# A change to a kernel

A Trainium2 kernel in raw Bass. Each change is traced through the code before it is run; then its result is given, and at the end why.

## The inputs

From the reference program:

~~~python
kernel_name = 'mk_xattn_ffn_d2_seqx_r4_3b4068'
~~~

The reference program's inputs, by name, type and shape:

~~~text
x: float32 [4, 512, 512]
ctx_1024: float32 [4, 512, 256]
fside_BxSx2_0: float32 [4, 512, 2]
L0_xattn_in_proj_w: float32 [512, 256]
L0_xattn_conv_w: float32 [512, 4]
L0_xattn_conv_b: float32 [512]
L0_xattn_x_proj_w: float32 [48, 512]
L0_xattn_dt_proj_w: float32 [512, 16]
L0_xattn_dt_proj_b: float32 [512]
L0_xattn_A_log: float32 [512, 16]
L0_xattn_D: float32 [512]
L0_ffn_weight: float32 [512, 512]
L0_ffn_scale: float32 [512]
L0_ffn_expert_masks: float32 [32, 512, 512]
L0_ffn_router_w: float32 [32, 512]
L1_xattn_Wq: float32 [512, 512]
L1_xattn_Wkv: float32 [256, 1024]
L1_xattn_Wout: float32 [512, 512]
L1_xattn_bout: float32 [512]
L1_ffn_gate_up_packed: int32 [2816, 64]
L1_ffn_gate_up_scales: float16 [4, 2816]
L1_ffn_down_packed: int32 [512, 176]
L1_ffn_down_scales: float16 [11, 512]
~~~

## The kernel

This version passes the check below. Parts that the changes do not touch are left out, as marked.

~~~python
import math
from contextlib import ExitStack
import concourse.bass as bass
from concourse import mybir
F32 = mybir.dt.float32
F16 = mybir.dt.float16
I32 = mybir.dt.int32
U32 = mybir.dt.uint32
ALU = mybir.AluOpType
ACT = mybir.ActivationFunctionType
AX = mybir.AxisListType
P = 128
B, S, D = 4, 512, 512
NT = S // P
TILES = B * NT
DT = D // P
LN_EPS = 1e-5
class Tally:
    def __init__(self, eng, sem):
        self.eng, self.sem, self.n = eng, sem, 0
    def mark(self, ins):
        ins.then_inc(self.sem, 1)
        self.n += 1
        return self.n
    def wait(self, n=None):
        self.eng.wait_ge(self.sem, self.n if n is None else n)
    def link(self, ins):
        self.mark(ins)
        self.wait()
class Space:
    def __init__(self, nc, ctx, tag):
        self.nc, self.ctx, self.tag, self.sems = nc, ctx, tag, []
    def sb(self, name, shape, dt=F32):
        return self.ctx.enter_context(self.nc.sbuf_tensor(f"{self.tag}_{name}", shape, dt))
    def ps(self, name, shape, dt=F32):
        return self.ctx.enter_context(self.nc.psum_tensor(f"{self.tag}_{name}", shape, dt))
    def sem(self, name):
        s = self.ctx.enter_context(self.nc.semaphore(f"{self.tag}_{name}"))
        self.sems.append(s)
        return s
# ... lines 41 to 44 left out
def layernorm_stats(nc, dve, chain, x_tiles, stats, mv):
    for t, x in enumerate(x_tiles):
        chain.mark(nc.vector.bn_stats(stats[:, t, :], x))
    chain.wait()
    for t in range(len(x_tiles)):
        chain.mark(nc.vector.bn_aggr(mv[:, t, :], stats[:, t, :]))
    chain.wait()
def stage_ssm(nc, X, ident, scratch, ins):
    DC, CK = 4, 2
# ... lines 54 to 63 left out
    with ExitStack() as ctx:
        sp_ = Space(nc, ctx, "ssm")
        sb, ps, sem = sp_.sb, sp_.ps, sp_.sem
# ... lines 67 to 83 left out
        stats = sb("stats", [P, TILES, 6])
        mv = sb("mv", [P, TILES, 2])
        rstd = sb("rstd", [P, TILES, 1])
# ... lines 87 to 94 left out
        ctx_in = [sem(f"ctx_in{i}") for i in range(B)]
# ... lines 96 to 102 left out
        mv_done, rooted, ln_done, bc_out, dA_done, dBu_done = (sem(n) for n in (
# ... lines 104 to 106 left out
        h_done, summed, y_done, turned, own, added = (sem(n) for n in (
# ... lines 108 to 124 left out
        with nc.Block() as block:
# ... lines 126 to 217 left out
            def _(act):
                def gate_u(nb, e):
                    if nb == 0:
                        act.wait_ge(conv_done, e + 1)
                        src = acc[:, e, :]
                    else:
                        act.wait_ge(inproj, DT * nb + e + 1)
                        src = psI[:, e % 2, :]
# ... lines 226 to 302 left out
            def _(pool):
# ... lines 304 to 313 left out
                def project(g):
                    pool.wait_ge(h_done, W * (g + 1))
                    if g >= RC:
                        pool.wait_ge(summed, W * (g - RC + 1))
                    nc.gpsimd.tensor_tensor(hC[:, 1, g % RC, :], dBu[:, g % RB, 1, :], BC[:, g % RING, 1, :], ALU.mult).then_inc(hC_done[1], 1)
# ... lines 319 to 331 left out
            def _(dve):
# ... lines 333 to 356 left out
                def project(g, w):
                    dve.wait_ge(h_done, W * g + w + 1)
                    if g >= RC:
                        dve.wait_ge(summed, W * (g - RC) + w + 1)
                    nc.vector.tensor_tensor(hC[:, w, g % RC, :], dA[:, (W * g + w) % RA, :], BC[:, g % RING, 1, :],
                                            ALU.mult).then_inc(hC_both if w else hC_done[0], 1)
# ... lines 363 to 438 left out
def stage_experts(nc, X, ident, ident16, scratch, row_sems, ins):
# ... lines 440 to 443 left out
    NW, NS, SLOTS = 22, 4, 4
    SPARE = NW - TILES
    rows, results = scratch
    sent, returned, mask_in = row_sems
    with ExitStack() as ctx:
        sp_ = Space(nc, ctx, "moe")
        sb, ps, sem = sp_.sb, sp_.ps, sp_.sem
# ... lines 451 to 478 left out
        stats = sb("stats", [P, TILES, 6])
        mv = sb("mv", [P, TILES, 2])
        rstd = sb("rstd", [P, TILES, 1])
        g = sb("g", [P, 2])
        psO = ps("psO", [P, SLOTS, D])
# ... lines 484 to 486 left out
        psT = psO[:, 0:2]
# ... lines 488 to 491 left out
        xT = spare[:, 0:2 * DT * S].rearrange("p (w c s) -> p w c s", w=2, c=DT)
# ... lines 493 to 502 left out
        loaded, tern_in, consts, mv_done, rooted, xn_done, hi_done, lo_done = (sem(n) for n in (
            "loaded", "tern_in", "consts", "mv_done", "rooted", "xn_done", "hi_done", "lo_done"))
        turned, xT_done, logits, lgT_done, gathered, less_done, exp_done, own = (sem(n) for n in (
            "turned", "xT_done", "logits", "lgT_done", "gathered", "less_done", "exp_done", "own"))
        cum, ranked, pos_done, tables, parts, evac, zeroed = (sem(n) for n in (
# ... lines 508 to 515 left out
        with nc.Block() as block:
# ... lines 517 to 613 left out
            def _(dve):
# ... lines 615 to 671 left out
                dve.wait_ge(consts, 10 + DT)
# ... lines 673 to 677 left out
                chain.wait()
                nc.vector.tensor_tensor_scan(CUM[:], keep[:], OH[:], 0.0, ALU.mult, ALU.add).then_inc(cum, 1)
# ... lines 680 to 682 left out
                nc.vector.reciprocal(XP[:, :, D + 1], den[:]).then_inc(pos_done, 1)
# ... lines 684 to 703 left out
                nc.vector.tensor_tensor(SI[:], Ef[:], Sf[:], ALU.subtract).then_inc(tables, 1)
# ... lines 705 to 720 left out
                for t in range(TILES):
                    dve.wait_ge(got[t // NT], 16)
                    nc.vector.tensor_tensor(X[:, t, :], X[:, t, :], XP[:, t, 0:D], ALU.add).then_inc(added, 1)
            @block.tensor
            def _(pe):
                def turn(t):
                    pe.wait_ge(xn_done, t + 1)
                    if t >= 2:
                        pe.wait_ge(xT_done, t - 1)
                    for c in range(DT):
                        mm = nc.tensor.transpose(psT[:, t % 2, c * P:(c + 1) * P], XP[:, t, c * P:(c + 1) * P], ident[:])
                    mm.then_inc(turned, 1)
                def score(b):
                    pe.wait_ge(xT_done, NT * (b + 1))
# ... lines 735 to 744 left out
                def turn_rows(t):
                    pe.wait_ge(lo_done, t + 1)
                    if t >= 2:
                        pe.wait_ge(evac, t - 1)
                    for h in range(2):
                        for c in range(DT):
                            mm = nc.tensor.transpose(psX[:, t % 2, h * DT + c, :], XH[:, t % 2, h, c * P:(c + 1) * P], ident16[:])
                    mm.then_inc(parts, 1)
# ... lines 753 to 769 left out
                pe.wait_ge(loaded, 32)
                pe.wait_ge(consts, 10 + DT)
# ... lines 772 to 783 left out
                turn_rows(0)
                turn_rows(1)
                for k in range(STEPS):
                    product(k)
                    if k + 2 < TILES:
                        turn_rows(k + 2)
        sp_.clear()
def stage_attention(nc, X, ident, ident16, ins):
    H, HD = 32, 16
    CK = 2
# ... lines 794 to 799 stand in the diff
    with ExitStack() as ctx:
        a_ = Space(nc, ctx, "att")
        sb = a_.sb
        Wq = sb("Wq", [P, DT, D])
        Wkv = sb("Wkv", [P, CK, 2 * D])
# ... lines 805 to 826 stand in the diff
            turns_f = c_.sb("turns_f", [P, 2, TILES, FQ])
            pos_in, loaded, consts, own, mv_done, rooted, ang_done, sin_done = (c_.sem(n) for n in (
                "pos_in", "loaded", "consts", "own", "mv_done", "rooted", "ang_done", "sin_done"))
            with nc.Block() as block:
# ... lines 831 to 860 stand in the diff
                                                       freq[:].rearrange("p (a f) -> p a f", f=HALF).unsqueeze(1).broadcast_to([P, TILES, AXES, HALF]), ALU.mult))
                    chain.link(nc.vector.tensor_scalar(ang[:, 0], ang[:, 1], PI / 2, None, ALU.add))
# ... lines 863 to 996 stand in the diff
                s_ = Space(nc, ctx2, f"soft_{run}")
                NP_ = 4
                Pr = s_.sb("Pr", [P, NP_, 2, S])
                mx = s_.sb("mx", [P, 3, NT, G])
                nm = s_.sb("nm", [P, 3, NT, 2 * G], F16)
                nmT = s_.sb("nmT", [2 * G, 3, S], F16)
                OT = s_.sb("OT", [P, S])
                rec = s_.sb("rec", [P, NT, G])
                psT = s_.ps("psT", [P, 2, 2, S])
                psS = s_.ps("psS", [P, 2, S])
                psO = s_.ps("psO", [P, S])
                psM = s_.ps("psM", [P, S])
                scored, maxed, nm_done, nm_turned, nmT_done, st_done, exp_done, av_done, ot_done, o_turned, o_done, own = (
# ... lines 1010 to 1015 stand in the diff
                with nc.Block() as block:
                    @block.tensor
                    def _(pe):
                        def project_out(k):
                            t, c = divmod(k, DT)
                            if t < NT:
                                if c == 0 and t >= 2:
                                    pe.wait_ge(xT_done, t - 1)
                                mm = nc.tensor.transpose(psT[:, 0, t % 2, c * P:(c + 1) * P], heads[:, t, c * P:(c + 1) * P], ident[:])
                                if c == DT - 1:
                                    mm.then_inc(turned, 1)
                            if t >= 1:
                                if c == 0:
                                    pe.wait_ge(xT_done, t)
                                    if t >= 3:
                                        pe.wait_ge(added, t - 2)
                                mm = nc.tensor.matmul(psT[:, 1, (t - 1) % 2, :], xT[:, c, (t - 1) * P:t * P], Wout[:, c, :],
                                                      start=(c == 0), stop=(c == DT - 1))
                                if c == DT - 1:
                                    mm.then_inc(proj, 1)
                        if b is None:
                            for k in range(CHUNKS):
                                project_out(k)
                            return
                        def score(g, j, qt):
                            i = (g * G + j) * NT + qt
                            k = -(-i * CHUNKS // SLOTS)
                            if ob is not None and k < CHUNKS and k * SLOTS // CHUNKS == i:
# ... lines 1044 to 1050 stand in the diff
                            if g >= LAG + 1:
                                pe.wait_ge(o_done, g - LAG)
                            elif g >= 1:
                                pe.wait_ge(nmT_done, g)
                            v = psM[:, 0:S // 2].bitcast(F16)
                            for qt in range(NT):
                                mm = nc.tensor.transpose(v[0:2 * G, qt * P:(qt + 1) * P], nm[:, g % 3, qt, :], ident16[:])
                            mm.then_inc(nm_turned, 1)
                        def key_scores(g, kt, pair):
                            i = (g * NT + kt) * 2 + pair
                            if kt == 0 and pair == 0:
                                pe.wait_ge(rows_in[g % 3], 32 * (g // 3 + 1))
                            if ob is not None and i == 0:
                                pe.wait_ge(xT_done, NT)
                            if ob is not None and i == 1:
                                pe.wait_ge(added, NT)
                            if i >= 2:
# ... lines 1068 to 1074 stand in the diff
                            pe.wait_ge(exp_done, i + 2)
# ... lines 1076 to 1082 stand in the diff
                            pe.wait_ge(ot_done, g + 1)
                            if g + LAG < NG:
                                pe.wait_ge(nmT_done, g + LAG + 1)
                            else:
                                pe.wait_ge(o_done, g)
                            for qt in range(NT):
                                mm = nc.tensor.transpose(psM[:, qt * P:(qt + 1) * P], OT[:, qt * P:(qt + 1) * P], ident[:])
                            mm.then_inc(o_turned, 1)
                        for g in range(-LAG, NG + 1):
                            ahead, here = g + LAG < NG, 0 <= g < NG
                            for kt in range(NT):
# ... lines 1094 to 1114 left out
                    def _(dve):
                        chain = Tally(dve, own)
                        def add_projection(t):
                            dve.wait_ge(biased, t + 1)
                            dve.wait_ge(proj, t + 1)
                            nc.vector.tensor_tensor(X4[:, ob, t, :], X4[:, ob, t, :], psT[:, 1, t % 2, :], ALU.add).then_inc(added, 1)
# ... lines 1121 to 1124 left out
                        def keep_results(g):
                            dve.wait_ge(av_done, NT * (g + 1))
                            if g >= 1:
                                dve.wait_ge(o_turned, g)
                            nc.vector.tensor_copy(OT[:], psO[:]).then_inc(ot_done, 1)
                        def normalise(g):
                            dve.wait_ge(o_turned, g + 1)
                            o = psM[:].rearrange("p (q h d) -> p q h d", q=NT, h=G)
                            chain.link(nc.vector.reciprocal(rec[:], o[:, :, :, HD]))
                            if ob is not None and g == 0:
# ... lines 1135 to 1140 stand in the diff
                                if m < NG:
                                    i = m * G * NT + n
                                    j, qt = i // NT % G, i % NT
                                    dve.wait_ge(scored, i + 1)
                                    nc.vector.tensor_reduce(mx[:, m % 3, qt, j:j + 1], psS[:, i % 2, :], AX.X, ALU.max).then_inc(maxed, 1)
                                if ob is not None:
                                    for t in range(NT):
                                        if m * G * NT + n == min(SLOTS - 1, ((t + 2) * DT - 1) * SLOTS // CHUNKS + 2):
                                            add_projection(t)
                                if g >= 1 and n == 4:
# ... lines 1151 to 1156 stand in the diff
                                    dve.wait_ge(nm_turned, m - 2)
                                chain.link(nc.vector.tensor_scalar(nm[:, m % 3, :, 0:G], mx[:, m % 3], -1.0, None, ALU.mult))
                                nc.vector.scalar_tensor_tensor(out=nm[:, m % 3, :, G:], in0=mx[:, m % 3], scalar=-1.0, in1=nm[:, m % 3, :, 0:G],
                                                               op0=ALU.mult, op1=ALU.subtract).then_inc(nm_done, 1)
                    @block.scalar
                    def _(act):
                        def keep_turned(t):
                            act.wait_ge(turned, t + 1)
                            nc.scalar.activation(xT[:, :, t * P:(t + 1) * P], psT[:, 0, t % 2, :].rearrange("p (c k) -> p c k", c=DT),
                                                 ACT.Copy).then_inc(xT_done, 1)
# ... lines 1167 to 1170 left out
                        def send_maxima(g):
# ... lines 1172 to 1174 left out
                            nc.scalar.activation(nmT[:, g % 3, :], psM[:, 0:S // 2].bitcast(F16)[0:2 * G, :], ACT.Copy).then_inc(nmT_done, 1)
                        for g in range(-LAG, NG):
                            if ob is not None and g < 0:
                                for t in range((g + LAG) * NT // LAG, (g + LAG + 1) * NT // LAG):
                                    keep_turned(t)
                            for n in range(2 * NT):
                                if g >= 0:
                                    i = g * NT * 2 + n
                                    act.wait_ge(st_done, i + 1)
                                    if i >= NP_:
                                        act.wait_ge(av_done, (i - NP_) // 2 + 1)
# ... lines 1186 to 1191 stand in the diff
                            nc.gpsimd.tensor_tensor(X4[:, ob, t, :], X4[:, ob, t, :], bout[:], ALU.add).then_inc(biased, 1)
                    @block.sync
                    def _(sp):
                        for g in range(NG if b is not None else 0):
                            sp.wait_ge(nmT_done, g + 1)
                            for w in range(2):
                                sp.dma_start(QT[HW + w:HW + w + 1, G * g:G * g + G, :], nmT[G * w:G * w + G, g % 3, :]).then_inc(rows_in[g % 3], 16)
# ... lines 1199 to 1207 stand in the diff
    INNER = JT * P
    GU = 2 * INNER
    PER = 8
    EPS = 1e-6
    with ExitStack() as ctx:
        m_ = Space(nc, ctx, "mlp")
        sb = m_.sb
        Vgu = sb("Vgu", [P, DT, GU], F16)
        Wd = sb("Wd", [P, JT, D])
        s_gu16 = sb("s_gu16", [P, 2 * JT, DT], F16)
# ... lines 1218 to 1220 left out
        mv = sb("mv", [P, TILES, 2])
        rstd = sb("rstd", [P, TILES, 1])
# ... lines 1223 to 1225 left out
        psQ = m_.ps("psQ", [P, DT, S])
# ... lines 1227 to 1229 left out
        xn_done, turned, xh_done, xl_done = (m_.sem(n) for n in ("xn_done", "turned", "xh_done", "xl_done"))
# ... lines 1231 to 1234 left out
        def normalise(nb):
            for t in range(NT):
                nc.vector.tensor_scalar(xb[:, t, :], X4[:, nb, t, :], mv4[:, nb, t, 0:1], rstd4[:, nb, t, :], ALU.subtract, ALU.mult).then_inc(xn_done, 1)
        def turn(pe):
            for t in range(NT):
                pe.wait_ge(xn_done, t + 1)
                for c in range(DT):
                    mm = nc.tensor.transpose(psQ[:, t, c * P:(c + 1) * P], xb[:, t, c * P:(c + 1) * P], ident[:])
                mm.then_inc(turned, 1)
        def high_parts(act):
            for t in range(NT):
                act.wait_ge(turned, t + 1)
                nc.scalar.activation(xh[:, :, t * P:(t + 1) * P], psQ[:, t, :].rearrange("p (c k) -> p c k", c=DT), ACT.Copy).then_inc(xh_done, 1)
        def low_parts(dve):
            for t in range(NT):
                dve.wait_ge(xh_done, t + 1)
                cols = slice(t * P, (t + 1) * P)
                nc.vector.tensor_tensor(xl[:, :, cols], psQ[:, t, :].rearrange("p (c k) -> p c k", c=DT), xh[:, :, cols],
                                        ALU.subtract).then_inc(xl_done, 1)
        with ExitStack() as ctx2:
            d_ = Space(nc, ctx2, "deq")
            words = d_.sb("words", [P, DT, GU], I32)
            stats = d_.sb("stats", [P, TILES, 6])
            t1 = [d_.sb(f"t1{i}", [P, GU], I32) for i in range(2)]
            t2 = d_.sb("t2", [P, GU], I32)
            consts, own, vals, freed = d_.sem("consts"), d_.sem("own"), d_.sem("vals"), d_.sem("freed")
            chunk_in = [d_.sem(f"chunk_in{i}") for i in range(DT)]
            down_in, scales_in, stat_own, mv_done, rooted = (d_.sem(n) for n in ("down_in", "scales_in", "stat_own", "mv_done", "rooted"))
            with nc.Block() as block:
                @block.sync
                def _(sp):
                    for g in range(DT):
                        for k in range(PER):
                            sp.dma_start(words[k:P:PER, g, :], ins["gate_upT"][g * 16:(g + 1) * 16, :]).then_inc(chunk_in[g], 16)
                @block.scalar
                def _(act):
                    for k in range(PER):
                        act.dma_start(Wd[k:P:PER].bitcast(I32), ins["downT"].rearrange("(g j) o -> j g o", j=P // PER)).then_inc(down_in, 16)
                    act.dma_start(s_d[:].rearrange("p g o -> p (g o)"), ins["down_scales"].rearrange("g o -> (g o)").partition_broadcast(P)).then_inc(down_in, 16)
                    act.dma_start(s_gu16[:], ins["gate_up_scalesT"].rearrange("(j p) g -> p j g", p=P)).then_inc(scales_in, 16)
                    act.wait_ge(mv_done, 1)
                    nc.scalar.activation(rstd[:], mv[:, :, 1:2], ACT.Sqrt).then_inc(rooted, 1)
                    high_parts(act)
                    for g in range(DT):
                        act.wait_ge(vals, g + 1)
                        half = t1[g % 2][:].bitcast(F16).rearrange("p (o w) -> p o w", w=2)[:, :, 0]
                        nc.scalar.activation(Vgu[:, g, :], half, ACT.Copy, scale=2.0 ** 14).then_inc(freed, 1)
# ... lines 1282 to 1285 left out
                def _(pool):
                    nc.gpsimd.iota(shift[:, 0:1], [[0, 1]], base=0, channel_multiplier=4).then_inc(consts, 1)
                @block.vector
                def _(dve):
                    chain = Tally(dve, own)
                    dve.wait_ge(consts, 1)
# ... lines 1292 to 1296 left out
                    nc.vector.tensor_scalar(mv[:, :, 1:2], mv[:, :, 1:2], LN_EPS, None, ALU.add).then_inc(mv_done, 1)
                    dve.wait_ge(rooted, 1)
# ... lines 1299 to 1311 left out
        first = sb("first", [P, 2, S])
# ... lines 1313 to 1320 left out
        grp, ev_a, ev_v, summed, silu_done, h_done, down = (
            m_.sem(n) for n in ("grp", "ev_a", "ev_v", "summed",
                                "silu_done", "h_done", "down"))
        wd_done = m_.sem("wd_done")
        squared, ms_done, root2, added, own = (m_.sem(n) for n in ("squared", "ms_done", "root2", "added", "own"))
        def run(b, nb, pb):
# ... lines 1327 to 1486 left out
def program(nc, ins, out):
    with ExitStack() as ctx:
        X = ctx.enter_context(nc.sbuf_tensor("X", [P, TILES, D], F32))
        ident = ctx.enter_context(nc.sbuf_tensor("ident", [P, P], F32))
        ident16 = ctx.enter_context(nc.sbuf_tensor("ident16", [P, P], F16))
# ... lines 1492 to 1498 left out
        results = nc.dram_tensor("results", (B * S, D), F32).ap()
# ... lines 1500 to 1509 left out
def kernel(**inputs):
# ... lines 1511 to 1515 left out
    ins = {name[3:]: nc.dram_tensor(name, a.shape, mybir.dt.from_np(a.dtype), kind="ExternalInput").ap() for name, a in arrays.items()}
# ... lines 1517 to 1519 left out
~~~

## The check

Each version is built for the chip and then run in the instruction-level simulator with its race detector on. The run must end, and the outputs must be finite and agree with the reference within bounds. A version can fail by a data race, a semaphore race, a deadlock, NaN or inf, wrong values, a read of memory that it has not written, or a refusal by the build. The simulator fills memory that was never written with NaN and refuses most reads of bytes that still belong to an earlier tile.

## Change 1, to the kernel above

~~~diff
--- before.py
+++ after.py
@@ -794,6 +794,8 @@
     AXES, HALF = 2, HD // 4
     FQ = AXES * HALF
     HW = 4 * HD
+    HK = HW + 2
+    HV = HD + 1
     G, NG = 4, H // 4
     SCALE = HD ** -0.5
     PI = math.pi
@@ -805,22 +807,23 @@
         Wout = sb("Wout", [P, DT, D])
         bout = sb("bout", [P, D])
         freq = sb("freq", [P, FQ])
-        ctxT = sb("ctxT", [P, CK, S])
+        ctxT = sb("ctxT", [P, B, CK, S])
         heads = sb("heads", [P, NT, D])
         xT = sb("xT", [P, DT, S])
         mv = sb("mv", [P, TILES, 2])
         rstd = sb("rstd", [P, TILES, 1])
         table = sb("table", [P, 2, 2, TILES, FQ])
-        QS = [sb("QS", [P, H, P], F16), sb("KS", [P, H, P], F16)]
-        rot = sb("rot", [P, D])
-        t_cos = sb("t_cos", [P, D])
-        t_sin = sb("t_sin", [P, D])
-        V = sb("V", [P, NT, H, 32])
+        parts16 = sb("parts16", [P, 2, H, HW], F16)
+        rot = sb("rot", [P, 2, D])
+        t_cos = sb("t_cos", [P, 2, D])
+        t_sin = sb("t_sin", [P, 2, D])
+        stats = sb("stats", [P, TILES, 6])
+        ctx_in = ctx.enter_context(nc.semaphore("att_ctx_in"))
+        V = sb("V", [P, NT, H * HV + 32 - HV])
         QT = sb("QT", [P, H, S], F16)
         KT = sb("KT", [P, H, S], F16)
         with ExitStack() as ctx2:
             c_ = Space(nc, ctx2, "attc")
-            stats = c_.sb("stats", [P, TILES, 6])
             pos = c_.sb("pos", [P, TILES, AXES])
             ang = c_.sb("ang", [P, 2, TILES, FQ])
             turns = c_.sb("turns", [P, 2, TILES, FQ], I32)
@@ -831,30 +834,33 @@
                 @block.sync
                 def _(sp):
                     sp.dma_start(pos[:], ins["pos"].rearrange("b (t p) a -> p (b t) a", p=P)).then_inc(pos_in, 16)
+                    sp.dma_start(ctxT[:, 0], ins["ctxT"][0].rearrange("(c p) s -> p c s", p=P)).then_inc(ctx_in, 16)
+                    sp.dma_start(Wkv[:], ins["Wkv"].rearrange("(c p) n -> p c n", p=P)).then_inc(loaded, 16)
                     sp.dma_start(Wq[:], ins["Wq"].rearrange("(c p) n -> p c n", p=P)).then_inc(loaded, 16)
-                    sp.dma_start(Wkv[:], ins["Wkv"].rearrange("(c p) n -> p c n", p=P)).then_inc(loaded, 16)
                     sp.dma_start(Wout[:], ins["Wout"].rearrange("(c p) n -> p c n", p=P)).then_inc(loaded, 16)
                     sp.dma_start(bout[:], ins["bout"].partition_broadcast(P)).then_inc(loaded, 16)
+                    for k in range(1, B):
+                        sp.dma_start(ctxT[:, k], ins["ctxT"][k].rearrange("(c p) s -> p c s", p=P)).then_inc(ctx_in, 16)
                     sp.wait_ge(loaded, 64)
+                    sp.wait_ge(ctx_in, 16)
                 @block.gpsimd
                 def _(pool):
                     nc.gpsimd.memset(V[:], 0.0).then_inc(consts, 1)
                     pool.wait_ge(consts, 1)
-                    nc.gpsimd.memset(V[:, :, :, HD:HD + 1], 1.0).then_inc(consts, 1)
+                    nc.gpsimd.memset(V[:, :, 0:H * HV].rearrange("p t (h e) -> p t h e", h=H)[:, :, :, HD:HV], 1.0).then_inc(consts, 1)
+                    pool.wait_ge(consts, 2)
+                    nc.gpsimd.memset(KT[HW:HK], 1.0).then_inc(consts, 1)
                 @block.scalar
                 def _(act):
                     act.wait_ge(ang_done, 1)
                     nc.scalar.activation(table[:, 1], ang[:], ACT.Sin).then_inc(sin_done, 1)
                     act.wait_ge(mv_done, 1)
-                    nc.scalar.activation(rstd[:], mv[:, :, 1:2], ACT.Sqrt).then_inc(rooted, 1)
+                    nc.scalar.activation(rstd[:, 0:NT], mv[:, 0:NT, 1:2], ACT.Sqrt).then_inc(rooted, 1)
                 @block.vector
                 def _(dve):
                     chain = Tally(dve, own)
                     for j in range(HALF):
                         chain.mark(nc.vector.memset(freq[:].rearrange("p (a f) -> p a f", f=HALF)[:, :, j:j + 1], 10000.0 ** (-j / HALF)))
-                    chain.mark(nc.vector.memset(QS[0][:, :, HW:], 0.0))
-                    chain.link(nc.vector.memset(QS[1][:, :, HW:], 0.0))
-                    chain.mark(nc.vector.memset(QS[1][:, :, HW:HW + 2], 1.0))
                     dve.wait_ge(pos_in, 16)
                     chain.link(nc.vector.tensor_tensor(ang[:, 1].rearrange("p t (a f) -> p t a f", f=HALF),
                                                        pos[:].unsqueeze(3).broadcast_to([P, TILES, AXES, HALF]),
@@ -863,134 +869,175 @@
                     chain.link(nc.vector.tensor_scalar(turns[:], ang[:], 1 / (2 * PI), None, ALU.mult))
                     chain.link(nc.vector.tensor_copy(turns_f[:], turns[:]))
                     nc.vector.scalar_tensor_tensor(out=ang[:], in0=turns_f[:], scalar=-2 * PI, in1=ang[:], op0=ALU.mult, op1=ALU.add).then_inc(ang_done, 1)
-                    layernorm_stats(nc, dve, chain, [X[:, t, :] for t in range(TILES)], stats, mv)
-                    nc.vector.tensor_scalar(mv[:, :, 1:2], mv[:, :, 1:2], LN_EPS, None, ALU.add).then_inc(mv_done, 1)
+                    layernorm_stats(nc, dve, chain, [X[:, t, :] for t in range(NT)], stats, mv)
+                    nc.vector.tensor_scalar(mv[:, 0:NT, 1:2], mv[:, 0:NT, 1:2], LN_EPS, None, ALU.add).then_inc(mv_done, 1)
                     dve.wait_ge(sin_done, 1)
                     chain.mark(nc.vector.tensor_scalar(table[:, 0], table[:, 1], SCALE, None, ALU.mult))
                     dve.wait_ge(rooted, 1)
-                    chain.mark(nc.vector.reciprocal(rstd[:], rstd[:]))
+                    chain.mark(nc.vector.reciprocal(rstd[:, 0:NT], rstd[:, 0:NT]))
             c_.clear()
         X4 = X[:].rearrange("p (b t) d -> p b t d", t=NT)
         mv4 = mv[:].rearrange("p (b t) k -> p b t k", t=NT)
         rstd4 = rstd[:].rearrange("p (b t) k -> p b t k", t=NT)
         table4 = table[:].rearrange("p s w (b t) f -> p s w b t f", t=NT)
         def project_in(b, run):
+            KEYS = 1
+            ORDER = ((KEYS, 0), (KEYS, 1), (0, 0), (KEYS, 2), (0, 1), (KEYS, 3), (0, 2), (0, 3))
+            FILLS = 2
             with ExitStack() as ctx2:
                 p_ = Space(nc, ctx2, f"qkv_{run}")
                 xn = p_.sb("xn", [P, NT, D])
                 psX = p_.ps("psX", [P, 2, DT * P])
-                psQ = p_.ps("psQ", [P, 3, D])
+                psQ = p_.ps("psQ", [P, 2, D])
+                psV = p_.ps("psV", [P, D])
                 psP = p_.ps("psP", [P, 3, 8, P], F16)
-                ctx_in, xn_done, turned, xT_done = (p_.sem(n) for n in ("ctx_in", "xn_done", "turned", "xT_done"))
-                proj, rot_done, hi_done, lo_done, v_done, parts, evac_a, evac_v, own = (
-                    p_.sem(n) for n in ("proj", "rot_done", "hi_done", "lo_done", "v_done", "parts", "evac_a", "evac_v", "own"))
+                xn_done, turned, xT_done = (p_.sem(n) for n in ("xn_done", "turned", "xT_done"))
+                proj, v_proj, v_done, taken, rot_done, hi_done, lo_done, parts, evac_a, evac_v, own, cos_done = (
+                    p_.sem(n) for n in ("proj", "v_proj", "v_done", "taken", "rot_done", "hi_done", "lo_done", "parts", "evac_a", "evac_v", "own", "cos_done"))
                 dst = (QT, KT)
-                hi_of = (lambda s: s[:, :, 0:2 * HD].rearrange("p h (r d) -> p h r d", r=2),
-                         lambda s: s[:, :, 0:HW].rearrange("p h (r w d) -> p h r w d", r=2, w=2)[:, :, :, 0, :])
-                lo_of = (lambda s: s[:, :, 2 * HD:HW].rearrange("p h (r d) -> p h r d", r=2),
-                         lambda s: s[:, :, 0:HW].rearrange("p h (r w d) -> p h r w d", r=2, w=2)[:, :, :, 1, :])
+                def rows_of(k, low):
+                    rows = parts16[:, k % 2].rearrange("p h (r w d) -> p h r w d", r=2, w=2)
+                    return rows[:, :, :, low, :] if ORDER[k][0] == KEYS else rows[:, :, low, :, :]
+                def twice(x):
+                    return x.rearrange("p (h d) -> p h d", h=H).unsqueeze(2).broadcast_to([P, H, 2, HD])
+                def kept(k, f, w):
+                    s, t = ORDER[k]
+                    return dst[s][0:HW].rearrange("p (f h w) n -> p f h w n", f=FILLS, w=2)[:, f, :, w, t * P:(t + 1) * P]
+                if run == "first":
+                    p_.sems.append(ctx_in)
                 with nc.Block() as block:
                     @block.sync
                     def _(sp):
-                        sp.dma_start(ctxT[:], ins["ctxT"][b].rearrange("(c p) s -> p c s", p=P)).then_inc(ctx_in, 16)
+                        if run == "first":
+                            sp.wait_ge(ctx_in, 16 * B)
                     @block.tensor
                     def _(pe):
-                        def project(t):
+                        def project(k):
+                            s, t = ORDER[k]
                             rows = slice(t * P, (t + 1) * P)
-                            if t >= 1:
-                                pe.wait_ge(rot_done, 2 * t - 1)
-                            for c in range(DT):
-                                mm = nc.tensor.matmul(psQ[:, 0, :], xT[:, c, rows], Wq[:, c, :], start=(c == 0), stop=(c == DT - 1))
+                            if k >= 2:
+                                pe.wait_ge(taken, k - 1)
+                            if s == KEYS:
+                                for c in range(CK):
+                                    mm = nc.tensor.matmul(psQ[:, k % 2, :], ctxT[:, b, c, rows], Wkv[:, c, 0:D], start=(c == 0), stop=(c == CK - 1))
+                            else:
+                                pe.wait_ge(xT_done, t + 1)
+                                for c in range(DT):
+                                    mm = nc.tensor.matmul(psQ[:, k % 2, :], xT[:, c, rows], Wq[:, c, :], start=(c == 0), stop=(c == DT - 1))
                             mm.then_inc(proj, 1)
-                            if t >= 1:
-                                pe.wait_ge(rot_done, 2 * t)
-                            for c in range(CK):
-                                mm = nc.tensor.matmul(psQ[:, 1, :], ctxT[:, c, rows], Wkv[:, c, 0:D], start=(c == 0), stop=(c == CK - 1))
-                            mm.then_inc(proj, 1)
+                        def project_values(t):
                             if t >= 1:
                                 pe.wait_ge(v_done, t)
                             for c in range(CK):
-                                mm = nc.tensor.matmul(psQ[:, 2, :], ctxT[:, c, rows], Wkv[:, c, D:], start=(c == 0), stop=(c == CK - 1))
-                            mm.then_inc(proj, 1)
-                        def turn_parts(t):
-                            for s in range(2):
-                                pe.wait_ge(hi_done, 2 * t + s + 1)
-                                pe.wait_ge(lo_done, 2 * t + s + 1)
-                                for q in range(4):
-                                    i = (2 * t + s) * 4 + q
-                                    if i >= 3:
-                                        j = i - 3
-                                        pe.wait_ge(evac_v if j % 2 else evac_a, j // 2 + 1)
-                                    for h in range(8):
-                                        mm = nc.tensor.transpose(psP[:, i % 3, h, :], QS[s][:, 8 * q + h, :], ident16[:])
-                                    mm.then_inc(parts, 1)
-                        for t in range(NT):
+                                mm = nc.tensor.matmul(psV[:], ctxT[:, b, c, t * P:(t + 1) * P], Wkv[:, c, D:], start=(c == 0), stop=(c == CK - 1))
+                            mm.then_inc(v_proj, 1)
+                        def turn_rows(t):
                             pe.wait_ge(xn_done, t + 1)
                             if t >= 2:
                                 pe.wait_ge(xT_done, t - 1)
                             for c in range(DT):
                                 mm = nc.tensor.transpose(psX[:, t % 2, c * P:(c + 1) * P], xn[:, t, c * P:(c + 1) * P], ident[:])
                             mm.then_inc(turned, 1)
-                        pe.wait_ge(ctx_in, 16)
-                        for t in range(NT + 1):
-                            if t < NT:
-                                pe.wait_ge(xT_done, t + 1)
-                                project(t)
-                            if t >= 1:
-                                turn_parts(t - 1)
+                        def turn_parts(k):
+                            pe.wait_ge(hi_done, k + 1)
+                            pe.wait_ge(lo_done, k + 1)
+                            for f in range(FILLS):
+                                i = FILLS * k + f
+                                if i >= 3:
+                                    pe.wait_ge(evac_a, i - 2)
+                                    pe.wait_ge(evac_v, i - 2)
+                                for h in range(8):
+                                    mm = nc.tensor.transpose(psP[:, i % 3, h, :], parts16[:, k % 2, 2 * (8 * f + h):2 * (8 * f + h) + 2, :], ident16[:])
+                                mm.then_inc(parts, 1)
+                        project(0)
+                        project(1)
+                        project_values(0)
+                        turn_rows(0)
+                        turn_rows(1)
+                        project_values(1)
+                        turn_rows(2)
+                        turn_rows(3)
+                        for k in range(len(ORDER)):
+                            if k + 2 < len(ORDER):
+                                project(k + 2)
+                            if 1 <= k < NT - 1:
+                                project_values(k + 1)
+                            turn_parts(k)
                     @block.scalar
                     def _(act):
-                        for t in range(NT):
+                        def keep_turned(t):
                             act.wait_ge(turned, t + 1)
                             nc.scalar.activation(xT[:, :, t * P:(t + 1) * P], psX[:, t % 2, :].rearrange("p (c k) -> p c k", c=DT),
                                                  ACT.Copy).then_inc(xT_done, 1)
-                        for t in range(NT + 1):
-                            for s in range(2):
-                                if t >= 1:
-                                    for q in (0, 2):
-                                        i = (2 * (t - 1) + s) * 4 + q
-                                        act.wait_ge(parts, i + 1)
-                                        nc.scalar.activation(dst[s][:, 8 * q:8 * q + 8, (t - 1) * P:t * P], psP[:, i % 3], ACT.Copy).then_inc(evac_a, 1)
-                                if t < NT:
-                                    act.wait_ge(rot_done, 2 * t + s + 1)
-                                    if t >= 1:
-                                        act.wait_ge(parts, (2 * (t - 1) + s + 1) * 4)
-                                    nc.scalar.activation(hi_of[s](QS[s]), rot[:].rearrange("p (h d) -> p h d", h=H).unsqueeze(2).broadcast_to([P, H, 2, HD]),
-                                                         ACT.Copy).then_inc(hi_done, 1)
-                            if t < NT:
-                                act.wait_ge(proj, 3 * t + 3)
-                                nc.scalar.activation(V[:, t, :, 0:HD], psQ[:, 2, :].rearrange("p (h d) -> p h d", h=H), ACT.Copy).then_inc(v_done, 1)
+                        def keep_values(t):
+                            act.wait_ge(v_proj, t + 1)
+                            nc.scalar.activation(V[:, t, 0:H * HV].rearrange("p (h e) -> p h e", h=H)[:, :, 0:HD], psV[:].rearrange("p (h d) -> p h d", h=H), ACT.Copy).then_inc(v_done, 1)
+                        def high_parts(k):
+                            act.wait_ge(rot_done, k + 1)
+                            if k >= 2:
+                                act.wait_ge(parts, FILLS * (k - 1))
+                            nc.scalar.activation(rows_of(k, 0), twice(rot[:, k % 2, :]), ACT.Copy).then_inc(hi_done, 1)
+                        def keep_first(k):
+                            for f in range(FILLS):
+                                i = FILLS * k + f
+                                act.wait_ge(parts, i + 1)
+                                nc.scalar.activation(kept(k, f, 0), psP[0:HW, i % 3], ACT.Copy).then_inc(evac_a, 1)
+                        keep_turned(0)
+                        keep_values(0)
+                        high_parts(0)
+                        for t in range(1, NT):
+                            keep_turned(t)
+                        for k in range(len(ORDER)):
+                            if k + 1 < len(ORDER):
+                                high_parts(k + 1)
+                            if k < NT - 1:
+                                keep_values(k + 1)
+                            keep_first(k)
                     @block.gpsimd
                     def _(pool):
-                        for t in range(NT):
-                            for s in range(2):
-                                pool.wait_ge(hi_done, 2 * t + s + 1)
-                                nc.gpsimd.tensor_tensor(lo_of[s](QS[s]), rot[:].rearrange("p (h d) -> p h d", h=H).unsqueeze(2).broadcast_to([P, H, 2, HD]),
-                                                        hi_of[s](QS[s]), ALU.subtract).then_inc(lo_done, 1)
+                        def rotate(k):
+                            pool.wait_ge(cos_done, k + 1)
+                            pool.wait_ge(taken, k + 1)
+                            if k >= 2:
+                                pool.wait_ge(hi_done, k - 1)
+                                pool.wait_ge(lo_done, k - 1)
+                            c2, s2, r2 = (x[:, k % 2, :].rearrange("p (a w) -> p a w", w=2) for x in (t_cos, t_sin, rot))
+                            nc.gpsimd.tensor_tensor(r2[:, :, 0], c2[:, :, 0], s2[:, :, 1], ALU.subtract).then_inc(own, 1)
+                            nc.gpsimd.tensor_tensor(r2[:, :, 1], s2[:, :, 0], c2[:, :, 1], ALU.add).then_inc(rot_done, 1)
+                        def low_parts(k):
+                            pool.wait_ge(hi_done, k + 1)
+                            pool.wait_ge(rot_done, k + 1)
+                            pool.wait_ge(own, k + 1)
+                            nc.gpsimd.tensor_tensor(rows_of(k, 1), twice(rot[:, k % 2, :]), rows_of(k, 0), ALU.subtract).then_inc(lo_done, 1)
+                        rotate(0)
+                        for k in range(len(ORDER)):
+                            if k + 1 < len(ORDER):
+                                rotate(k + 1)
+                            low_parts(k)
                     @block.vector
                     def _(dve):
-                        chain = Tally(dve, own)
+                        def take(k):
+                            s, t = ORDER[k]
+                            dve.wait_ge(proj, k + 1)
+                            if k >= 2:
+                                dve.wait_ge(rot_done, k - 1)
+                            src = psQ[:, k % 2, :].rearrange("p (h a w) -> p h a w", h=H, w=2)
+                            cos, sin = (table4[:, s, w, b, t, :].unsqueeze(1).unsqueeze(3).broadcast_to([P, H, FQ, 2]) for w in range(2))
+                            nc.vector.tensor_tensor(t_cos[:, k % 2, :].rearrange("p (h a w) -> p h a w", h=H, w=2), src, cos, ALU.mult).then_inc(cos_done, 1)
+                            nc.vector.tensor_tensor(t_sin[:, k % 2, :].rearrange("p (h a w) -> p h a w", h=H, w=2), src, sin, ALU.mult).then_inc(taken, 1)
+                        def keep_second(k):
+                            for f in range(FILLS):
+                                i = FILLS * k + f
+                                dve.wait_ge(parts, i + 1)
+                                nc.vector.tensor_copy(kept(k, f, 1), psP[HW:P, i % 3]).then_inc(evac_v, 1)
                         for t in range(NT):
                             nc.vector.tensor_scalar(xn[:, t, :], X4[:, b, t, :], mv4[:, b, t, 0:1], rstd4[:, b, t, :], ALU.subtract, ALU.mult).then_inc(xn_done, 1)
-                        for t in range(NT + 1):
-                            for s in range(2):
-                                if t < NT:
-                                    dve.wait_ge(proj, 3 * t + s + 1)
-                                    src = psQ[:, s, :].rearrange("p (h a w) -> p h a w", h=H, w=2)
-                                    cos, sin = (table4[:, s, w, b, t, :].unsqueeze(1).unsqueeze(3).broadcast_to([P, H, FQ, 2]) for w in range(2))
-                                    chain.mark(nc.vector.tensor_tensor(t_cos[:].rearrange("p (h a w) -> p h a w", h=H, w=2), src, cos, ALU.mult))
-                                    chain.link(nc.vector.tensor_tensor(t_sin[:].rearrange("p (h a w) -> p h a w", h=H, w=2), src, sin, ALU.mult))
-                                    if 2 * t + s >= 1:
-                                        dve.wait_ge(lo_done, 2 * t + s)
-                                    c2, s2, r2 = (x[:].rearrange("p (a w) -> p a w", w=2) for x in (t_cos, t_sin, rot))
-                                    chain.link(nc.vector.tensor_tensor(r2[:, :, 0], c2[:, :, 0], s2[:, :, 1], ALU.subtract))
-                                    nc.vector.tensor_tensor(r2[:, :, 1], s2[:, :, 0], c2[:, :, 1], ALU.add).then_inc(rot_done, 1)
-                                    dve.wait_ge(rot_done, 2 * t + s + 1)
-                                if t >= 1:
-                                    for q in (1, 3):
-                                        i = (2 * (t - 1) + s) * 4 + q
-                                        dve.wait_ge(parts, i + 1)
-                                        nc.vector.tensor_copy(dst[s][:, 8 * q:8 * q + 8, (t - 1) * P:t * P], psP[:, i % 3]).then_inc(evac_v, 1)
+                        for k in range(len(ORDER)):
+                            take(k)
+                            if k >= 2:
+                                keep_second(k - 2)
+                        keep_second(len(ORDER) - 2)
+                        keep_second(len(ORDER) - 1)
                 p_.clear()
         def attend(b, ob, run):
             with ExitStack() as ctx2:
@@ -1010,6 +1057,8 @@
                     s_.sem(n) for n in ("scored", "maxed", "nm_done", "nm_turned", "nmT_done", "st_done", "exp_done", "av_done", "ot_done", "o_turned", "o_done", "own"))
                 rows_in = [s_.sem(f"rows_in{i}") for i in range(3)]
                 turned, xT_done, proj, biased, added = (s_.sem(n) for n in ("turned", "xT_done", "proj", "biased", "added"))
+                first = run == "first"
+                stat_own, var_done, var_rooted, rstd_done = (s_.sem(n) for n in ("stat_own", "var_done", "var_rooted", "rstd_done"))
                 LAG = 2
                 CHUNKS = (NT + 1) * DT
                 SLOTS = LAG * G * NT
@@ -1044,7 +1093,7 @@
                                 project_out(k)
                             if i >= 2:
                                 pe.wait_ge(maxed, i - 1)
-                            nc.tensor.matmul(psS[:, i % 2, :], QT[:, g * G + j, qt * P:(qt + 1) * P], KT[:, g * G + j, :],
+                            nc.tensor.matmul(psS[:, i % 2, :], QT[0:HW, g * G + j, qt * P:(qt + 1) * P], KT[0:HW, g * G + j, :],
                                              start=True, stop=True).then_inc(scored, 1)
                         def turn_maxima(g):
                             pe.wait_ge(nm_done, g + 1)
@@ -1068,7 +1117,7 @@
                                 pe.wait_ge(exp_done, i - 1)
                             for w in range(2):
                                 h = g * G + 2 * pair + w
-                                mm = nc.tensor.matmul(psT[:, i % 2, w, :], KT[:, h, kt * P:(kt + 1) * P], QT[:, h, :], start=True, stop=True)
+                                mm = nc.tensor.matmul(psT[:, i % 2, w, :], KT[0:HK, h, kt * P:(kt + 1) * P], QT[0:HK, h, :], start=True, stop=True)
                             mm.then_inc(st_done, 1)
                         def values(g, kt):
                             i = (g * NT + kt) * 2
@@ -1076,7 +1125,7 @@
                             if kt == 0 and g >= 1:
                                 pe.wait_ge(ot_done, g)
                             for j in range(G):
-                                mm = nc.tensor.matmul(psO[32 * j:32 * j + 32, :], V[:, kt, g * G + j, :], Pr[:, (i + j // 2) % NP_, j % 2, :],
+                                mm = nc.tensor.matmul(psO[32 * j:32 * j + 32, :], V[:, kt, HV * (g * G + j):HV * (g * G + j) + 32], Pr[:, (i + j // 2) % NP_, j % 2, :],
                                                       start=(kt == 0), stop=(kt == NT - 1))
                             mm.then_inc(av_done, 1)
                         def turn_results(g):
@@ -1135,6 +1184,20 @@
                                 dve.wait_ge(turned, NT)
                             nc.vector.tensor_tensor(heads[:].rearrange("p q (h d) -> p q h d", d=HD)[:, :, G * g:G * g + G, :], o[:, :, :, 0:HD],
                                                     rec[:].unsqueeze(3).broadcast_to([P, NT, G, HD]), ALU.mult).then_inc(o_done, 1)
+                        rest = Tally(dve, stat_own)
+                        def row_stats(g):
+                            if 0 <= g < 6:
+                                for t in (NT + 2 * g, NT + 2 * g + 1):
+                                    rest.mark(nc.vector.bn_stats(stats[:, t, :], X[:, t, :]))
+                            if g == 6:
+                                rest.wait()
+                                for t in range(NT, TILES):
+                                    rest.mark(nc.vector.bn_aggr(mv[:, t, :], stats[:, t, :]))
+                                rest.wait()
+                                nc.vector.tensor_scalar(mv[:, NT:, 1:2], mv[:, NT:, 1:2], LN_EPS, None, ALU.add).then_inc(var_done, 1)
+                            if g == NG:
+                                dve.wait_ge(var_rooted, 1)
+                                nc.vector.reciprocal(rstd[:, NT:], rstd[:, NT:]).then_inc(rstd_done, 1)
                         for g in range(-LAG, NG + 1):
                             m = g + LAG
                             for n in range(G * NT):
@@ -1151,6 +1214,8 @@
                                     keep_results(g - 1)
                                 if g >= 1 and n == 9:
                                     normalise(g - 1)
+                                if first and n == 12:
+                                    row_stats(g)
                             if m < NG:
                                 dve.wait_ge(maxed, (m + 1) * G * NT)
                                 if m >= 3:
@@ -1186,6 +1251,9 @@
                                     nc.scalar.activation(Pr[:, i % NP_], psT[:, i % 2], ACT.Exp).then_inc(exp_done, 1)
                                 if n == 2 and 0 <= g + LAG - 1 < NG:
                                     send_maxima(g + LAG - 1)
+                            if first and g == NG - 1:
+                                act.wait_ge(var_done, 1)
+                                nc.scalar.activation(rstd[:, NT:], mv[:, NT:, 1:2], ACT.Sqrt).then_inc(var_rooted, 1)
                     @block.gpsimd
                     def _(pool):
                         for t in range(NT if ob is not None else 0):
@@ -1199,9 +1267,9 @@
                 s_.clear()
         project_in(0, "first")
         attend(0, None, "first")
-        with nc.Fori(1, B) as b:
-            project_in(b, "next")
-            attend(b, b - 1, "next")
+        for b in range(1, B):
+            project_in(b, f"next{b}")
+            attend(b, b - 1, f"next{b}")
         attend(None, B - 1, "last")
 def stage_mlp(nc, X, ident, ins):
     JT = 11
~~~

### Trace

1. The hunks, in order.
 - Constants: `HK = 66`, `HV = 17`.
 - Buffers: `ctxT` holds four batches; `QS` gives way to `parts16`; `rot`, `t_cos`, `t_sin` are doubled; `stats` moves out of the setup scope; new semaphore `ctx_in`; `V` is packed to 559 columns.
 - Setup block: all `ctxT` loads move here, the KT rows are set by Pool, and row statistics cover only the first NT tiles.
 - `project_in`: new ORDER of eight items, PSUM psX/psQ/psV/psP, rotation on Pool, two evacuators.
 - `attend`: operands cut to HW or HK partitions, V slices at stride 17, statistics of tiles 4..15 in the first run.
 - Driver: `Fori` becomes a Python loop with tags `next1`..`next3`.

2. SBUF, since the total may be near the limit.
 - X 32768, ident 512, ident16 256: 33536.
 - Wq, Wkv, Wout 24576; bout 2048; freq 32: 60192.
 - ctxT 16384; heads and xT 16384; mv and rstd 192; table 2048: 95200.
 - parts16 8192; rot, t_cos, t_sin 12288; stats 384; V 4*559*4 = 8944: 125008.
 - QT and KT 65536: 190544.
 - In `attend`: Pr 16384, mx 192, nm 192, nmT 3072, OT 2048, rec 64, together 21952, giving 212496.
 - About 208 KiB usable is about 212,800, so about 300 bytes remain. Lines 1492 to 1498 of `program` are left out, so an allocation there cannot be excluded. On the printed lines it fits.

3. PSUM in `project_in`: psX 2, psQ 2, psV 1, psP 3 (8*128*2 = 2048 B each) make 8 banks. It fits exactly.

4. Setup loads. Four DMAs mark one semaphore: `sp.dma_start(ctxT[:, 0], ...).then_inc(ctx_in, 16)`, then, for k = 1, 2, 3, `sp.dma_start(ctxT[:, k], ...).then_inc(ctx_in, 16)`. All four are issued before `sp.wait_ge(loaded, 64)` and `sp.wait_ge(ctx_in, 16)`. Is 16 proof that batch 0 landed?
 - The final count is 64. The wait asks for 16 with up to four DMAs in flight.
 - The Trainium skill's DMA page says each participating engine posts its own +1, that completion is not FIFO per issuing engine, and that with two DMAs on one semaphore a threshold can be filled by the later DMA's early completions.
 - Thus some +1s of k = 1 plus a share of k = 0 can make 16. `loaded >= 64` covers Wkv, Wq, Wout and bout, on another semaphore.
 - First reader: `project(0)` in `project_in(0, "first")`, which multiplies `ctxT[:, b, c, rows]`. PE has no wait on ctx_in. The sync engine's `sp.wait_ge(ctx_in, 16 * B)` stands in the same block as PE, so it does not hold PE back.
 - The suspicion stands: a wait that different increments can meet. By contrast `loaded` is waited at its full 64, and `rows_in` has separate semaphores.

5. Clearing `ctx_in`: `p_.sems.append(ctx_in)` has `p_.clear()` reset it after the first project block, where sync has waited for 64. All increments precede the clear. This closes.

6. KT rows: `memset(KT[HW:HK], 1.0)` writes partitions 64 and 65 for all heads; `kept` writes only `dst[s][0:HW]`, so they survive every batch. QT rows 64 and 65 come from the `rows_in` DMAs, and `key_scores` waits for 32*(g//3+1). `score` reads 0:HW only. No unwritten partition is read.

7. V: head 31 starts at 527 and its 32 columns end at 559, the width. Columns 17..31 of a slice belong to the next head, or to zeros for the last; their products land in psO rows that `normalise` skips, since it uses `o[..., 0:HD]` and `HD`. They are finite because the block writes every t before `attend`. Correct.

8. `parts16` layout: keys put hi/lo in w, queries put hi/lo in r, as the removed lambdas did, so the four products match. Fill f, pair h: heads 2(8f+h) and the next one land in PSUM partitions 0..63 and 64..127. `kept(k, f, w)` picks head (f h w) accordingly. ACT reads partitions 0..63 and DVE 64..127 of one bank: different quadrants, which the skill's PSUM page allows.

9. Deadlock over the eight items.
 - k=0: PE runs project 0 and 1, values 0, turns 0 and 1; values 1 needs v_done 1, which ACT gives after `keep_turned(0)`. Turn 3 needs xT_done 2; ACT first does `high_parts(0)`, whose rotate(0) needs take(0), whose proj 1 is out.
 - k=3: project(5) needs taken 4, take(3) needs proj 4 issued at k=1. Fills 6 and 7 need evac 4 and 5; `keep_second(2)` follows take(4), whose proj 5 was issued at k=2.
 - k=7: no further project; fills 14 and 15 need evac 12 and 13, given by items 5 and 6. `keep_second(6)` comes after the loop and waits only on parts 13 and 14. No cycle.

10. Slot reuse: `take(k)` waits rot_done k-1, `rotate(k)` waits hi_done and lo_done k-1, `high_parts(k)` waits parts 2(k-1), and `low_parts` follows hi_done of the same item. The counts fit two slots.
 - `high_parts` reads both halves of rot but waits only `rot_done`; the first half marks `own`. Is the first half complete? Each Q7 core starts an instruction after its share of the previous one, and Pool is strict FIFO, so the later completion on all cores covers the earlier share. The skill does not state how a detector regards it; a lesser doubt remains.
 - psQ reuse likewise waits only `taken`, the later of two DVE reads in a FIFO.

11. Late statistics: g = 0..5 cover tiles 4..15; g = 6 aggregates after `rest.wait()` and marks var_done; ACT takes the root after its g = 7 loop; DVE inverts at g = 8, n = 12. DVE's `keep_results(7)` at n = 4 already needs all exps, so ACT can reach the root. No cycle, and the next project block follows.

12. Weighing. The wait at 16 on a semaphore fed by four concurrent loads is the main suspicion, and it stands in the setup block, before any doubt in `project_in`. Tight SBUF and the `rot_done`-only wait are possible but not shown. The forecast is a semaphore race at `sp.wait_ge(ctx_in, 16)`; the remaining hope for a pass is a simulator that completes one queue's DMAs in order.

Verdict before the run: it fails with a semaphore race (chance of passing: 35 in 100).

### Result

The version failed with a data race.

~~~text
RaceCondition: Single-core race (core 0)
READ(att_freq) without proper synchronization with prior op WRITE(att_freq) which is DVE instruction #758, but this READ is only synchronized with DVE instructions through #757.
Prior Instruction I-11703 : DVE Memset out=[dt.float32@att_freq_set:[[8, 128], [4, 2]]] mode=Const constant=1065353216  update:S[attc_own]++1
Current Instruction I-11708 : DVE TensorTensor wait:S[attc_pos_in]>=16 out=[dt.float32@attc_ang_set+128:[[256, 128], [1, 128]]] in=[dt.float32@attc_pos_set:[[32, 128], [1, 32], [0, 4]], dt.float32@att_freq_set:[[8, 128], [0, 16], [1, 8]]] op=AluOpType.mult  update:S[attc_own]++1
~~~

## Trying a fix

The message pairs DVE #758, Memset I-11703, the j = 0 write of `freq` with constant 1.0, with TensorTensor I-11708, which reads all of `freq`. That read waits only for `attc_pos_in` and is synchronized with DVE through #757. The four memsets are only marked on `own`. The removed `chain.link(nc.vector.memset(QS[1][:, :, HW:], 0.0))` also waited for those marks, so deleting it left queue order alone. A repair can wait for all four marks before the read; `chain.wait()` after the loop does so without restoring `QS`. Step 4 suspects a separate lost order: `sp.wait_ge(ctx_in, 16)` might count increments of `ctxT[:, 1]` to `ctxT[:, 3]`. Issuing those three loads after the wait leaves only batch 0 to satisfy it.

~~~diff
--- before.py
+++ after.py
@@ -840,8 +840,8 @@
                     sp.dma_start(Wout[:], ins["Wout"].rearrange("(c p) n -> p c n", p=P)).then_inc(loaded, 16)
                     sp.dma_start(bout[:], ins["bout"].partition_broadcast(P)).then_inc(loaded, 16)
+                    sp.wait_ge(loaded, 64)
+                    sp.wait_ge(ctx_in, 16)
                     for k in range(1, B):
                         sp.dma_start(ctxT[:, k], ins["ctxT"][k].rearrange("(c p) s -> p c s", p=P)).then_inc(ctx_in, 16)
-                    sp.wait_ge(loaded, 64)
-                    sp.wait_ge(ctx_in, 16)
                 @block.gpsimd
                 def _(pool):
@@ -862,4 +862,5 @@
                     for j in range(HALF):
                         chain.mark(nc.vector.memset(freq[:].rearrange("p (a f) -> p a f", f=HALF)[:, :, j:j + 1], 10000.0 ** (-j / HALF)))
+                    chain.wait()
                     dve.wait_ge(pos_in, 16)
                     chain.link(nc.vector.tensor_tensor(ang[:, 1].rearrange("p t (a f) -> p t a f", f=HALF),
~~~

The new wait asks for `own` at 4, which the four memsets supply, so every write of `freq` is complete before the read. The three late loads stay in flight past the setup block as before; the first project block still waits for 64 and then clears. No buffer or count grows. Left-out lines, the tight SBUF total and a fault in the new rotation or evacuation code that this race hid remain the risks; the recounted slot waits make a pass likely. Chance of passing: 84 in 100.

The patched version passed the check.

The pass bears out `chain.wait()` as the cure of the `freq` race; the patched version was not run on a chip. The `ctx_in` hunk was never run alone, so whether the check needed it is not proven. It gives up an overlap: the loads of `ctxT[:, 1]` to `ctxT[:, 3]` are issued only after batch 0 and the four `loaded` transfers have landed. A second semaphore for those three would keep it.

## Why change 1 failed

The deciding rule is the message's: a read needs a wait or an explicit drain that covers its writer even when both run on the DVE queue. The Trainium skill's VectorE page agrees that the DRAIN does not make a same-engine read-after-write safe, and asks for a semaphore. Before the change, `link` on a `QS` memset waited on the whole `own` count and so protected `freq` too.

That page also measured that one intervening DVE op removes the staleness. Three memsets follow the j = 0 one, but the j = 3 memset is the last DVE instruction before the read. Whether its column comes out stale on a chip was not run: unclear.

The trace in hindsight. Step 1 recorded that `QS` gives way to `parts16`, but no step listed the waits that went with the `QS` memsets. The deleted `chain.link`, the unchanged `chain.mark(nc.vector.memset(freq[:]...` beside it and `self.wait()` inside `link` would have shown the loss.

Step 4 is right that by the count alone 16 can be made by the wrong increments: the later loads' increments are ordered neither after that wait nor after the increments it should count. Whether stale bytes of `ctxT[:, 0]` could follow is less sure than the step says. The DMA page that it names also has each engine's increment land after that engine's earlier writes, and the loads behind `loaded` at 64 are issued after `ctxT[:, 0]` on the same queue, so that count may already cover it. The failing run did not report this wait. In the patched version the three later loads follow the wait. Step 12 forecast it as the first fault met, yet the `freq` read is an early DVE instruction of the same setup block.

Step 10 is right that `high_parts` rests on `rot_done` alone. The patched version keeps that wait and passed; `low_parts` also has `pool.wait_ge(own, k + 1)`.

To carry over. When a change deletes instructions that carried a `link`, list what earlier marks that wait also covered, and check that each later access that rested on them, same-engine reads included, is still ordered by some other wait or an explicit drain.
